# Attention shift rows: transpose and placement into `q_back` moved from TensorE and ScalarE to VectorE and GpSimd

A Trainium2 kernel in raw Bass, reviewed for correctness before it was run.

## The reference

~~~python
import numpy as np
import jax
import jax.numpy as jnp
def _softmax(x, axis=-1):
    return jax.nn.softmax(x, axis=axis)
def _gelu(x):
    return jax.nn.gelu(x, approximate=True)
def _silu(x):
    return jax.nn.silu(x)
def _sigmoid(x):
    return jax.nn.sigmoid(x)
def _layernorm(x, axis=-1, eps=1e-05):
    m = jnp.mean(x, axis=axis, keepdims=True)
    v = jnp.var(x, axis=axis, keepdims=True)
    return (x - m) / jnp.sqrt(v + eps)
def _scatter_add(tgt, idx, src, axis=0):
    return tgt.at[idx].add(src)
def _segment_sum(src, seg, n):
    return jax.ops.segment_sum(src, seg, n)
kernel_name = 'mk_recurrent_d1_jaxref_r4_b70172'
def setup_inputs(seed: int=0):
    np.random.seed(seed)
    _w = jnp.asarray
    def _L0_attn_setup():
        import jax, jax.numpy as jnp
        import numpy as np
        NUM_HEADS = 16
        key = jax.random.key(seed)
        ks = jax.random.split(key, 11)
        B, S, D = (4, 256, 256)
        M = 128
        hd = D // NUM_HEADS
        s = 0.02
        return {'x': jax.random.normal(ks[0], (B, S, D), jnp.float32), 'Wq': jax.random.normal(ks[1], (D, D), jnp.float32) * s, 'bq': jax.random.normal(ks[2], (D,), jnp.float32) * s, 'Wk': jax.random.normal(ks[3], (D, D), jnp.float32) * s, 'bk': jax.random.normal(ks[4], (D,), jnp.float32) * s, 'Wv': jax.random.normal(ks[5], (D, D), jnp.float32) * s, 'bv': jax.random.normal(ks[6], (D,), jnp.float32) * s, 'Wo': jax.random.normal(ks[7], (D, D), jnp.float32) * s, 'bo': jax.random.normal(ks[8], (D,), jnp.float32) * s, 'rel_k': jax.random.normal(ks[9], (2 * M + 1, hd), jnp.float32), 'rel_v': jax.random.normal(ks[10], (2 * M + 1, hd), jnp.float32)}
    _L0_attn_in = _L0_attn_setup()
    def _L0_ffn_setup():
        import jax, jax.numpy as jnp
        import numpy as np
        D = 256
        H = 1024
        E = 8
        B, N = (2, 512)
        key = jax.random.key(seed)
        ks = jax.random.split(key, 5)
        x = jax.random.normal(ks[0], (B, N, D), dtype=jnp.float32)
        W1 = jax.random.normal(ks[1], (E, D, H), dtype=jnp.float32) / np.sqrt(D)
        W2 = jax.random.normal(ks[2], (E, H, D), dtype=jnp.float32) / np.sqrt(H)
        Wg = jax.random.normal(ks[3], (D, E), dtype=jnp.float32) / np.sqrt(D)
        bg = jax.random.normal(ks[4], (E,), dtype=jnp.float32) * 0.01
        return {'x': x, 'W1': W1, 'W2': W2, 'Wg': Wg, 'bg': bg}
    _L0_ffn_in = _L0_ffn_setup()
    _d = {'L0_attn_x': _L0_attn_in['x'], 'L0_attn_Wq': _L0_attn_in['Wq'], 'L0_attn_bq': _L0_attn_in['bq'], 'L0_attn_Wk': _L0_attn_in['Wk'], 'L0_attn_bk': _L0_attn_in['bk'], 'L0_attn_Wv': _L0_attn_in['Wv'], 'L0_attn_bv': _L0_attn_in['bv'], 'L0_attn_Wo': _L0_attn_in['Wo'], 'L0_attn_bo': _L0_attn_in['bo'], 'L0_attn_rel_k': _L0_attn_in['rel_k'], 'L0_attn_rel_v': _L0_attn_in['rel_v'], 'L0_ffn_W1': _L0_ffn_in['W1'], 'L0_ffn_W2': _L0_ffn_in['W2'], 'L0_ffn_Wg': _L0_ffn_in['Wg'], 'L0_ffn_bg': _L0_ffn_in['bg']}
    _x0 = _d['L0_attn_x']
    _d['L0_attn_x'] = jax.random.normal(jax.random.fold_in(jax.random.key(seed), 1), (2, 2048, 256), dtype=_x0.dtype)
    del _x0
    return _d
def reference(L0_attn_x, L0_attn_Wq, L0_attn_bq, L0_attn_Wk, L0_attn_bk, L0_attn_Wv, L0_attn_bv, L0_attn_Wo, L0_attn_bo, L0_attn_rel_k, L0_attn_rel_v, L0_ffn_W1, L0_ffn_W2, L0_ffn_Wg, L0_ffn_bg):
    def _L0_attn_ref(x, Wq, bq, Wk, bk, Wv, bv, Wo, bo, rel_k, rel_v):
        import jax, jax.numpy as jnp
        import numpy as np
        NUM_HEADS = 16
        B, S, D = x.shape
        H = NUM_HEADS
        hd = D // H
        M = (rel_k.shape[0] - 1) // 2
        def proj(W, b):
            return (x @ W.T + b).reshape(B, S, H, hd).transpose(0, 2, 1, 3)
        q = proj(Wq, bq)
        k = proj(Wk, bk)
        v = proj(Wv, bv)
        r = jnp.arange(S)
        idx = jnp.clip(r[None, :] - r[:, None], -M, M) + M
        rpk = rel_k[idx]
        rpv = rel_v[idx]
        content = jnp.einsum('bhqd,bhkd->bhqk', q, k)
        relative = jnp.einsum('bhqd,qkd->bhqk', q, rpk)
        scores = (content + relative) / jnp.sqrt(jnp.float32(hd))
        w = jax.nn.softmax(scores, axis=-1)
        out = jnp.einsum('bhqk,bhkd->bhqd', w, v) + jnp.einsum('bhqk,qkd->bhqd', w, rpv)
        out = out.transpose(0, 2, 1, 3).reshape(B, S, D)
        return out @ Wo.T + bo
    def _L0_ffn_ref(x, W1, W2, Wg, bg):
        import jax, jax.numpy as jnp
        import numpy as np
        D = 256
        H = 1024
        E = 8
        B, N = (2, 512)
        b, n, d = x.shape
        e = Wg.shape[1]
        xf = x.reshape(b * n, d)
        logits = xf @ Wg + bg
        one_hot = jax.nn.one_hot(jnp.argmax(logits, axis=-1), e, dtype=x.dtype)
        h = jax.nn.gelu(jnp.einsum('td,edh->eth', xf, W1), approximate=True)
        y = jnp.einsum('eth,ehd->etd', h, W2)
        out = jnp.einsum('etd,te->td', y, one_hot)
        return out.reshape(b, n, d)
    x = L0_attn_x
    xn = _layernorm(x, axis=-1)
    s = _L0_attn_ref(xn, L0_attn_Wq, L0_attn_bq, L0_attn_Wk, L0_attn_bk, L0_attn_Wv, L0_attn_bv, L0_attn_Wo, L0_attn_bo, L0_attn_rel_k, L0_attn_rel_v)
    g = _silu(_L0_ffn_ref(xn, L0_ffn_W1, L0_ffn_W2, L0_ffn_Wg, L0_ffn_bg))
    x = x + s * g
    return x
_drawn_inputs = setup_inputs
def setup_inputs(seed=0):
    import zlib
    import numpy as np
    out = dict(_drawn_inputs(seed))
    spreads = {}
    factors = {'L0_attn_Wq': 4.998,
     'L0_attn_bq': 8.0,
     'L0_attn_Wk': 8.0,
     'L0_attn_bk': 64.0,
     'L0_attn_Wv': 8.0,
     'L0_attn_bv': 25.07,
     'L0_attn_bo': 7.984,
     'L0_attn_rel_k': 4.4,
     'L0_ffn_bg': 7.518}
    for name, (base, spread) in spreads.items():
        noise = np.random.default_rng([zlib.crc32(name.encode()), seed]).standard_normal(out[name].shape)
        drawn = base * np.exp(spread * noise) if base else spread * noise
        out[name] = jnp.asarray(drawn.astype(out[name].dtype))
    for name, factor in factors.items():
        out[name] = (out[name] * factor).astype(out[name].dtype)
    return out
~~~

## The kernel before

This version passed the check below.

Parts that the change does not touch are left out, as marked.

~~~python
from contextlib import ExitStack
import concourse.bass as bass
from concourse import mybir
F32 = mybir.dt.float32
BF16 = mybir.dt.bfloat16
I32 = mybir.dt.int32
ALU = mybir.AluOpType
ACT = mybir.ActivationFunctionType
AX_X = mybir.AxisListType.X
P = 128
B, S, D = 2, 2048, 256
HEADS, HD = 16, 16
NBH = HEADS * B
NB = S // P
TILES = B * S // P
DC = D // P
M = 128
NE, FF = 8, 1024
FC = FF // P
XT = TILES + NE - 1
RING = 3
OUT_ROWS = (TILES + RING) * P
EPS = 1e-5
SCALE = HD ** -0.5
LOWEST = -3.0e38
TERMS = 3
KTERM = (2, 1, 0, 1, 0, 0)
RUNS = (3, 2, 1)
ROWS = sum(RUNS) * HD
SHIFTS = 6
ALLROWS = ROWS + SHIFTS
BAND = 3 * P
RELS = 2 * M + 1
WIN = 4 * P
NEARW = 2 * M
CH = 4
CW = S // CH
LAG_R = 14
LAG_T = 18
LAG_O = LAG_T + 5
# ... lines 41 to 60 left out
def project(nc, io, dram, con, lg_all, pos_i, expert_i):
    CT = 4
    CHUNKS = TILES // CT
    QT = 2 * CT
    PAIRS = CHUNKS // 2
    CTOK = CT * P
    HALF = HEADS // DC
    FIRST, REST = slice(0, QT), slice(QT, TILES)
    STACK_COUNT = 16 * 2 * TERMS
    with ExitStack() as ctx:
        def sb(name, shape, dt):
            return ctx.enter_context(nc.sbuf_tensor(name, shape, dt))
        def sem(name):
            return ctx.enter_context(nc.semaphore(name))
# ... lines 75 to 93 left out
        tp = [ctx.enter_context(nc.psum_tensor(f"tp{i}", [P, 512], F32)) for i in range(2)]
        pq = [ctx.enter_context(nc.psum_tensor(f"pq{i}", [P, 512], F32)) for i in range(2)]
        pv = [ctx.enter_context(nc.psum_tensor(f"pv{i}", [P, 512], F32)) for i in range(2)]
# ... lines 97 to 116 left out
        pr = ctx.enter_context(nc.psum_tensor("pr", [P, 2, TILES * NE], F32))
# ... lines 118 to 157 left out
        with nc.Block() as block:
# ... lines 159 to 217 left out
            def _(dve):
# ... lines 219 to 300 left out
                TE = [P, TILES, NE]
# ... lines 302 to 319 left out
                ET = [P, NE, TILES]
# ... lines 321 to 336 left out
                XE = [P, XT, NE]
# ... lines 338 to 341 left out
            @block.scalar
            def _(act):
                def root(part, tiles):
                    act.wait_ge(var_ready, part + 1)
                    nc.scalar.activation(std[:, tiles], var[:, tiles], ACT.Sqrt).then_inc(std_ready, 1)
                def turn(c, half):
                    wait(act, vg_mm, c * CT - CT)
                    for k in range(CT):
                        act.wait_ge(tr_mm, c * CT + k + 1)
                        nc.scalar.activation(xT[half][:, :, k * P:(k + 1) * P], tp[k % 2][:, 0:D].rearrange("p (c m) -> p c m", c=DC),
                                             ACT.Copy).then_inc(xT_evac, 1)
                def bias(c, half, stack_count, follow=True):
                    for of in range(2):
                        wait(act, stacked[of][half], stack_count)
                    for u in range(4):
                        act.wait_ge(qk_mm, c * 4 + u + 1)
                        b = bqk[:, u // 2, u % 2:u % 2 + 1]
                        nc.scalar.activation(qf[half][u][:, :], pq[u % 2][:, :], ACT.Identity, bias=b)
# ... lines 360 to 362 left out
                def second(c, half, u):
                    act.wait_ge(rest_ready, c * 4 + u + 1)
                    nc.scalar.activation(terms[half][u][:, 1, :], qf[half][u][:, :], ACT.Copy).then_inc(second_ready, 1)
                root(0, FIRST)
                act.wait_ge(w_in, 16 * 8)
                turn(0, 0)
                turn(1, 1)
# ... lines 370 to 384 left out
            def _(pe):
# ... lines 386 to 427 left out
                nc.tensor.matmul(pr[:, 0, :], before[:, :], ohv, start=True, stop=True)
                nc.tensor.matmul(pr[:, 1, :], ones[:, :], ohv, start=True, stop=True).then_inc(counts_mm, 1)
def attend(nc, io, dram, con, pos_i, slots, attn):
    with ExitStack() as ctx:
        def sb(name, shape, dt):
            return ctx.enter_context(nc.sbuf_tensor(name, shape, dt))
        def sem(name):
            return ctx.enter_context(nc.semaphore(name))
        def two(name, shape, dt):
            return [sb(f"{name}{i}", shape, dt) for i in range(2)]
        q_front = two("q_front", [ROWS, S], BF16)
# ... lines 439 to 454 left out
        lm = sb("lm", [P, CH, 3], F32)
        rmax = two("rmax", [P, NB], F32)
        negm = two("negm", [P, NB], F32)
        neg_scale = sb("neg_scale", [P, 1], F32)
        rel_ends = two("rel_ends", [P, NB, 3], F32)
        sh = sb("sh", [P, CH, 2], F32)
        shb = two("shb", [P, CH, SHIFTS], BF16)
        rden = sb("rden", [P, NB], F32)
        zero = sb("zero", [P, CH, 2], F32)
        empty = sb("empty", [P, XT, 2], I32)
        tok_i = sb("tok_i", [P, TILES, 2], I32)
        outT = pwin_T[:, 0, S - CW:S]
        v_raw = pwin_T[:, 1, S - CW:S - CW + NB * HD].rearrange("p (i d) -> p i d", d=HD)
        ps1 = [ctx.enter_context(nc.psum_tensor(f"ps1_{i}", [P, 512], F32)) for i in range(2)]
        pst = [ctx.enter_context(nc.psum_tensor(f"pst{i}", [P, 512], F32)) for i in range(2)]
        pout = ctx.enter_context(nc.psum_tensor("pout", [P, 512], F32))
        prel = ctx.enter_context(nc.psum_tensor("prel", [P, 512], F32))
        pband = ctx.enter_context(nc.psum_tensor("pband", [P, 512], F32))
        psmall = ctx.enter_context(nc.psum_tensor("psmall", [P, 512], F32))
        pnear = psmall[:, 0:NEARW]
        prow = psmall[0:SHIFTS, NEARW:512].bitcast(BF16)
        const_in = sem("const_in")
        const_set = sem("const_set")
        shift_set = sem("shift_set")
        qf_in = [sem(f"qf_in{i}") for i in range(2)]
        kf_in = [sem(f"kf_in{i}") for i in range(2)]
        back_in = [sem(f"back_in{i}") for i in range(2)]
# ... lines 482 to 491 left out
        max_link = sem("max_link")
        rmax_ready = sem("rmax_ready")
        negm_ready = sem("negm_ready")
        shift_link = sem("shift_link")
        shift_ready = sem("shift_ready")
        rows_tp = sem("rows_tp")
        rows_copied = sem("rows_copied")
        band_ready = sem("band_ready")
        prob_out = [sem(f"prob_out{r}") for r in range(4)]
        win_in = [sem(f"win_in{i}") for i in range(2)]
        st_mm = sem("st_mm")
        exp_done = sem("exp_done")
        pv_done = sem("pv_done")
# ... lines 505 to 548 left out
            return pieces(j, g, 2, 2)
        def all_pieces(j, g):
            return pieces(j, g, 0, 1)
        def near_columns(j):
            bl = band_blocks(j)
            return bl[0] * P, (bl[-1] + 1) * P
        CONSTS = 18
        with nc.Block() as block:
            @block.sync
            def _(sp):
                def step(hb, off):
                    if at_start(hb) and off == 1 - NB:
                        sp.dma_start(rv_ends[:, 0, :], io["rel_v"][0, :].partition_broadcast(P)).then_inc(const_in, 16)
                        sp.dma_start(rv_ends[:, 1, :], io["rel_v"][2 * M, :].partition_broadcast(P)).then_inc(const_in, 16)
                        sp.wait_ge(const_set, 1)
                        sp.dma_start(rv_win[:, 0, 0:HD], io["rel_v"][0:M, :]).then_inc(const_in, 16)
                        sp.dma_start(rv_win[:, 1, 0:HD], io["rel_v"][M:2 * M, :]).then_inc(const_in, 16)
                        sp.wait_ge(const_set, CONSTS + 3)
                    if off % NB == 0:
                        x = Step(hb, off + NB)
# ... lines 569 to 572 left out
                    if off % NB == 2:
                        x = Step(hb, off)
                        if x.valid:
                            wait(sp, st_mm, x.count(64, -64))
                            load_stack(q_back[x.par], q_tab, 0, x, back_in[x.par])
                            load_stack(k_left[x.par], k_tab, 1, x, back_in[x.par])
                            load_stack(k_right[x.par], k_tab, 1, x, back_in[x.par])
                    if off % NB == 4:
                        x = Step(hb, off)
                        if x.valid:
                            wait(sp, near_pv, x.count(2, -2))
                            wait(sp, v_built, x.count(1, 0))
                            sp.dma_start(v_raw, v_tab[x.n]).then_inc(v_in, 16)
                    if hb == 1 and off < TILES:
                        sp.dma_start(dram["x_s"][off * P:(off + 1) * P, 0, :], x_tok[off * P:(off + 1) * P, :]).then_inc(x_copied, 16)
                    if hb == 2 and off == 2:
                        sp.wait_ge(slots_filled, 16 * TILES)
                        sp.dma_start(slots[:, :, :], dram["slots"].rearrange("(t p) k -> p t k", p=P)).then_inc(slots_in, 16)
                    if off % CH != 1:
# ... lines 592 to 600 left out
                    if x.valid:
                        sp.wait_ge(rel_out[r], x.count(16, 16))
                        wait(sp, bandT_mm, x.count(16, min(4 * r + 5, NB) - 32))
                        wait(sp, prob_out[r], x.count(16, -16))
                        s0, s1 = 4 * r + (r == 0), 4 * r + 4 - (r == 3)
# ... lines 606 to 611 left out
                    if z.valid:
                        sp.wait_ge(prob_out[z.r], z.count(16, 16))
                        wait(sp, winT_mm, z.count(16, 4 * z.r + 4 - 8))
                        sp.dma_start(pwin[z.r % 2][:, :, :], sheared(dram["band_p"], z.par, 4 * z.r, 4, BAND, BAND + 1, 0, NEARW)).then_inc(win_in[z.r % 2], 16)
                    x = Step(hb, off + LAG_R - 3)
                    r = x.r
                    if x.valid:
                        sp.wait_ge(sides_done, x.count(4, r + 1))
                        wait(sp, rel_in[x.par][r], x.count2(32 if r in (0, 3) else 16, 0))
                        sp.dma_start(dram["rel"][x.par, 4 * r:4 * r + 4].rearrange("s p w -> p s w"), rel[r % 2][:, :, :]).then_inc(rel_out[r], 16)
                q_tab, k_tab, v_tab = dram["q_terms"], dram["k_terms"], dram["v"]
# ... lines 623 to 637 left out
            def _(pool):
                pool.memset(rv_win[:, :, :], 0.0).then_inc(const_set, 1)
                pool.memset(zero[:, :, :], 0.0).then_inc(const_set, 1)
                pool.memset(part[:, :, :, :], LOWEST).then_inc(const_set, 1)
                for p in range(2):
                    pool.memset(rel_ends[p][:, :, :], 0.0).then_inc(const_set, 1)
                    pool.memset(rel[p][:, :, 0:1], 0.0).then_inc(const_set, 1)
                    pool.memset(band[p][:, 0, 0:P], 0.0).then_inc(const_set, 1)
                    pool.memset(band[p][:, NB - 1, BAND - P:BAND], 0.0).then_inc(const_set, 1)
                    for v in (v_far[0][p], v_far[1][p]):
                        pool.memset(v[:, :, HD:HD + 1], 1.0)
                        pool.memset(v[:, :, HD + 1:32], 0.0).then_inc(const_set, 1)
                pool.memset(left_mask[:, :], 1.0).then_inc(const_set, 1)
                pool.memset(rv_left[:, :], 0.0).then_inc(const_set, 1)
                pool.memset(neg_scale[:, :], -SCALE).then_inc(const_set, 1)
                pool.wait_ge(const_set, CONSTS)
                pool.affine_select(out=left_mask[:, :], in_=left_mask[:, :], compare_op=ALU.is_gt, fill=0.0, base=0,
                                   pattern=[[1, P]], channel_multiplier=-1).then_inc(const_set, 1)
                pool.wait_ge(const_in, 16 * 4)
                nc.gpsimd.tensor_tensor(rv_left[:, 0:HD], rv_ends[:, 0, :], rv_ends[:, 1, :], ALU.subtract).then_inc(const_set, 1)
                nc.gpsimd.tensor_tensor(rv_win[:, :, 0:HD], rv_win[:, :, 0:HD], rv_ends[:, :, :], ALU.subtract).then_inc(const_set, 1)
                pool.wait_ge(const_set, CONSTS + 3)
                zero_sides = zero[:, :, :].unsqueeze(3).to_broadcast([P, CH, 2, M - 1])
                def copied(dst, src):
                    return nc.gpsimd.tensor_tensor(dst, src, zero[:, :, :], ALU.add)
                def step(hb, off):
                    w = Step(hb, off - LAG_T - 1)
                    if w.valid:
                        pool.wait_ge(bandT_evac, w.count(16, w.s + 1))
                        if w.s == 0:
                            wait(pool, all_pv, w.count(1, 0))
                        own = probs_T[w.s % 2][:, w.s * P:(w.s + 1) * P]
                        nc.gpsimd.tensor_tensor(left_T[:, w.s, :], own, left_mask[:, :], ALU.mult).then_inc(left_ready, 1)
                    y = Step(hb, off - 4)
                    if off % CH == 0 and y.valid:
                        g = y.count(4, y.r)
                        k = y.count(20, 5 * y.r)
                        four = slice(4 * y.r, 4 * y.r + 4)
                        t = shb[y.r % 2][:, :, :].rearrange("p g (k t) -> p g k t", k=2)
                        pool.wait_ge(rmax_ready, g + 1)
                        wait(pool, rows_tp, y.count(4, y.r - 1))
                        nc.gpsimd.tensor_tensor(sh[:, :, :], rel_ends[y.par][:, four, 0:2],
                                                rmax[y.par][:, four].unsqueeze(2).to_broadcast([P, CH, 2]), ALU.subtract).then_inc(shift_link, 1)
                        pool.wait_ge(shift_link, k + 1)
                        copied(t[:, :, :, 0], sh[:, :, :]).then_inc(shift_link, 1)
                        pool.wait_ge(shift_link, k + 2)
                        nc.gpsimd.tensor_tensor(sh[:, :, :], sh[:, :, :], t[:, :, :, 0], ALU.subtract).then_inc(shift_link, 1)
                        pool.wait_ge(shift_link, k + 3)
                        copied(t[:, :, :, 1], sh[:, :, :]).then_inc(shift_link, 1)
                        pool.wait_ge(shift_link, k + 4)
                        nc.gpsimd.tensor_tensor(sh[:, :, :], sh[:, :, :], t[:, :, :, 1], ALU.subtract).then_inc(shift_link, 1)
                        pool.wait_ge(shift_link, k + 5)
                        copied(t[:, :, :, 2], sh[:, :, :]).then_inc(shift_ready, 1)
                        wait(pool, band_ready, y.count(16, 4 * y.r + 4 - 32))
                        nc.gpsimd.tensor_tensor(negm[y.par][:, four], rmax[y.par][:, four], neg_scale[:, 0:1].to_broadcast([P, CH]),
                                                ALU.mult).then_inc(negm_ready, 1)
                    x = Step(hb, off + LAG_R - 3)
                    if off % CH == 1 and x.valid:
# ... lines 696 to 698 left out
                        sides = rel[x.r % 2][:, :, :].rearrange("p g (b w) -> p g b w", w=M)[:, :, 0:4:3, 1:M]
                        nc.gpsimd.tensor_tensor(sides, ends.unsqueeze(3).to_broadcast([P, CH, 2, M - 1]), zero_sides, ALU.add).then_inc(sides_done, 1)
                    z = Step(hb, off)
                    if off % NB == 9 and z.valid:
                        pool.wait_ge(v_in, z.count(16, 16))
                        wait(pool, all_pv, z.count(1, -1))
                        for k in range(2):
                            ins = nc.gpsimd.tensor_tensor(v_far[k][z.par][:, :, 0:HD], v_raw,
                                                          rv_ends[:, k, :].unsqueeze(1).to_broadcast([P, NB, HD]), ALU.add)
                        ins.then_inc(v_built, 1)
                    if at_start(hb) and off == 0:
                        pool.iota(empty[:, :, 0].rearrange("p (a r) -> p a r", r=RING), pattern=[[0, XT // RING], [P, RING]], base=TILES * P,
# ... lines 711 to 714 left out
                        pool.wait_ge(tok_set, 4)
                        pool.dma_start(dram["slots"].rearrange("(t p) k -> p t k", p=P), empty[:, :, :]).then_inc(slots_set, 16)
                    if hb == 1 and off < TILES:
                        if off == 0:
                            pool.wait_ge(slots_set, 16)
                        pool.indirect_dma_start(out=dram["slots"][:, :], out_offset=bass.IndirectOffsetOnAxis(ap=pos_i[:, off:off + 1], axis=0),
                                                in_=tok_i[:, off, :], in_offset=None).then_inc(slots_filled, 16)
                loop(step)
            @block.tensor
            def _(pe):
                def step(hb, off):
                    a = Step(hb, off)
                    t = Step(hb, off - LAG_T)
                    x = Step(hb, off + LAG_R)
                    w = Step(hb, off - LAG_T - 1)
                    y = Step(hb, off - 6)
                    o = Step(hb, off - LAG_O)
                    ended = Step(hb, off - LAG_T - 2)
                    def shift_rows():
                        pe.wait_ge(shift_ready, y.count(4, y.r + 1))
                        wait(pe, rows_copied, y.count(4, y.r))
                        if w.valid:
                            wait(pe, winT_evac, w.count(16, w.s + 1))
                        for g in range(CH):
                            mm = nc.tensor.transpose(prow[0:SHIFTS, g * P:(g + 1) * P], shb[y.r % 2][:, g, :], con["ident_bf"][:, :])
                        mm.then_inc(rows_tp, 1)
                    def turn_back():
                        pe.wait_ge(out_evac, o.count(1, 1))
                        wait(pe, norm_done, o.count(1, 0))
                        wait(pe, r_evac, x.count(16, x.s + 1) if x.valid else NBH * 16)
                        for r in range(CH):
                            mm = nc.tensor.transpose(prel[:, r * P:(r + 1) * P], pwin_T[:, 0, S - CW + r * P:S - CW + (r + 1) * P], con["ident"][:, :])
# ... lines 747 to 757 left out
                    def key_values():
                        if w.s == 0:
                            pe.wait_ge(v_built, w.count(1, 1))
                            wait(pe, out_evac, w.count(1, 0))
                        pe.wait_ge(exp_done, w.count(64, 4 * w.s + 4))
# ... lines 763 to 772 left out
                    if t.valid and t.s == 0:
                        if at_start(hb) and t.n == 0:
                            pe.wait_ge(shift_set, 8)
                            pe.wait_ge(const_set, CONSTS + 3)
                        pe.wait_ge(back_in[t.par], t.count2(144, 144))
                        pe.wait_ge(rows_copied, t.count(4, 3))
                    for u in range(CH):
                        if a.valid:
# ... lines 781 to 786 left out
                        if t.valid:
                            wait(pe, exp_done, t.count(64, 4 * t.s + u - 1))
                            if t.s == 0 and u == CH - 1:
                                pe.wait_ge(rows_copied, t.count(4, 4))
                            for kind, c0, c1 in far_pieces(t.s, u):
                                k = dict(right=k_right, left=k_left)[kind][t.par]
                                mm = nc.tensor.matmul(pst[u % 2][:, c0:c1], k[:, t.s * P:(t.s + 1) * P], q_back[t.par][:, u * CW + c0:u * CW + c1],
                                                      start=True, stop=True)
                            mm.then_inc(st_mm, 1)
                        if u == 0 and ended.s == NB - 1 and ended.valid:
                            pe.wait_ge(left_ready, ended.count(16, 16))
                            left_values().then_inc(all_pv, 1)
                        if u == 1 and x.valid:
                            if x.s == 0:
                                pe.wait_ge(qf_in[x.par], x.count2(48, 48))
                            wait(pe, r_evac, x.count(16, x.s))
                            if t.s == LAG_O - LAG_T:
                                wait(pe, norm_done, t.count(1, 0))
                            nc.tensor.matmul(prel[:, 0:RELS], q_front[x.par][:, x.s * P:(x.s + 1) * P], con["rel_k"][:, :], start=True, stop=True).then_inc(r_mm, 1)
                        if u == 1 and off % CH == 2 and y.valid:
                            shift_rows()
                        if u == (2 if w.s == 0 else 1) and w.valid:
                            key_values()
                        if u >= 2 and w.s == NB - 1 and w.valid:
                            pe.wait_ge(winT_evac, w.count(16, 16))
                            near_values(u - 2).then_inc(near_pv, 1)
                        if u == 2 and o.s == NB - 1 and o.valid:
                            turn_back()
                    if t.valid:
# ... lines 816 to 819 left out
                            b = t.s - i + 1
                            mm = nc.tensor.transpose(pband[:, (i - t.s + 1) * P:(i - t.s + 2) * P], band[t.par][:, i, b * P:(b + 1) * P], con["ident"][:, :])
                        mm.then_inc(bandT_mm, 1)
                        if t.g == 0:
                            pe.wait_ge(win_in[t.r % 2], t.count(32, 16 * (t.r // 2 + 1)))
                        wait(pe, winT_evac, t.count(16, t.s))
                        if off % CH == 2 and y.valid:
                            pe.wait_ge(rows_copied, y.count(4, y.r + 1))
                        for b in range(2):
                            mm = nc.tensor.transpose(pnear[:, b * P:(b + 1) * P], pwin[t.r % 2][:, t.g, b * P:(b + 1) * P], con["ident"][:, :])
                        mm.then_inc(winT_mm, 1)
                loop(step)
            @block.vector
            def _(dve):
                for p in range(2):
                    nc.vector.memset(k_left[p][ROWS:ALLROWS, :], 0.0).then_inc(shift_set, 1)
                    nc.vector.memset(k_right[p][ROWS:ALLROWS, :], 1.0).then_inc(shift_set, 1)
                dve.wait_ge(shift_set, 4)
                for p in range(2):
                    nc.vector.memset(k_left[p][ROWS:ROWS + 3, :], 1.0).then_inc(shift_set, 1)
                    nc.vector.memset(k_right[p][ROWS:ROWS + 3, :], 0.0).then_inc(shift_set, 1)
                dve.wait_ge(const_set, CONSTS + 3)
                def step(hb, off):
                    a = Step(hb, off)
                    i = a.s
                    w = Step(hb, off - LAG_T - 1)
                    last = Step(hb, off - 1)
                    four = slice(4 * last.r, 4 * last.r + 4)
                    links = last.count(8, 2 * last.r)
                    def piece_maxima():
                        dve.wait_ge(s1_used, last.count(64, 16 * last.r + 16))
                        nc.vector.tensor_reduce(lm[:, :, :], part[:, four, :, :], AX_X, ALU.max).then_inc(max_link, 1)
                    def add_relative():
                        dve.wait_ge(max_link, links + 1)
                        dve.wait_ge(ends_done, last.count(4, last.r + 1))
                        nc.vector.tensor_tensor(lm[:, :, :], lm[:, :, :], rel_ends[last.par][:, four, :], ALU.add).then_inc(max_link, 1)
                    def row_maxima():
                        dve.wait_ge(max_link, links + 2)
                        wait(dve, negm_ready, last.count(4, last.r + 1 - 8))
                        nc.vector.tensor_reduce(rmax[last.par][:, four], lm[:, :, :], AX_X, ALU.max).then_inc(rmax_ready, 1)
                    maxima = (piece_maxima, add_relative, row_maxima)
                    def window():
                        dve.wait_ge(winT_mm, w.count(16, w.s + 1))
                        if w.s == 0:
                            wait(dve, near_pv, w.count(2, 0))
                        if w.s == NB - CH:
                            wait(dve, back_mm, w.count(1, 0))
                            if Step(hb, off - LAG_T - 1 + NB).valid:
                                dve.wait_ge(v_built, w.count(1, 2))
                        nc.vector.tensor_copy(pwin_T[:, :, w.s * P:(w.s + 1) * P], pnear.rearrange("p (b c) -> p b c", b=2)).then_inc(winT_evac, 1)
                    for u in range(CH):
                        if a.valid and a.g == 0 and u == 0:
                            dve.wait_ge(rel_in[a.par][a.r], a.count2(32 if a.r in (0, 3) else 16, 32 if a.r in (0, 3) else 16))
                        if a.valid:
                            dve.wait_ge(s1_mm, a.count(64, 4 * a.s + u + 1))
# ... lines 875 to 877 left out
                            for kind, sel in [(kind, sel) for kind, sel in parts if sel]:
# ... lines 879 to 883 left out
                                    ins = nc.vector.tensor_tensor_reduce(dst, src, dst, 1.0, LOWEST, ALU.add, ALU.max, peak)
                                else:
                                    ins = nc.vector.tensor_reduce(peak, src, AX_X, ALU.max)
                            ins.then_inc(s1_used, 1)
                        if u == 0 and w.valid:
                            window()
                        if last.valid and last.g == CH - 1 and u < 3:
                            maxima[u]()
                    o = Step(hb, off - LAG_O)
                    if o.s == NB - 1 and o.valid:
                        back = prel[:, :].rearrange("p (r g d) -> p r g d", r=CH, g=CH)
                        rv = rden[:, :].rearrange("p (r g) -> p r g", r=CH)
                        dve.wait_ge(back_mm, o.count(1, 1))
                        nc.vector.reciprocal(rv, back[:, :, :, HD]).then_inc(den_ready, 1)
                        dve.wait_ge(den_ready, o.count(1, 1))
                        dst = attn[:, o.n, :, :].rearrange("p (g r) d -> p r g d", g=CH)
                        nc.vector.tensor_tensor(dst, back[:, :, :, 0:HD], rv.unsqueeze(3).to_broadcast([P, CH, CH, HD]), ALU.mult).then_inc(norm_done, 1)
                loop(step)
            @block.scalar
            def _(act):
                def step(hb, off):
                    ended = Step(hb, off - LAG_T - 2)
                    x = Step(hb, off + LAG_R)
                    t = Step(hb, off - LAG_T)
                    y = Step(hb, off - 5)
                    shifted = Step(hb, off - 6)
                    w = Step(hb, off - LAG_T - 1)
                    def finished():
                        act.wait_ge(all_pv, ended.count(1, 1))
                        nc.scalar.activation(outT, pout[:, :], ACT.Copy).then_inc(out_evac, 1)
                    def near_keys():
                        c0, c1 = near_columns(w.s)
                        b0 = (w.s - 1) * P
                        act.wait_ge(bandT_mm, w.count(16, w.s + 1))
                        nc.scalar.activation(probs_T[w.s % 2][:, c0:c1], pband[:, c0 - b0:c1 - b0], ACT.Copy).then_inc(bandT_evac, 1)
                    def relative():
                        act.wait_ge(r_mm, x.count(16, x.s + 1))
                        if x.g == 0:
                            before = Step(hb, off + LAG_R - 8)
                            wait(act, rel_out[before.r], before.count(16, 16) if before.valid else 0)
                            wait(act, ends_done, x.count(4, x.r - 1))
                        nc.scalar.activation(rel[x.r % 2][:, x.g, M:M + RELS], prel[:, 0:RELS], ACT.Copy).then_inc(r_evac, 1)
                    def shift_rows():
                        act.wait_ge(rows_tp, shifted.count(4, shifted.r + 1))
                        nc.scalar.activation(q_back[shifted.par][ROWS:ALLROWS, shifted.r * CW:(shifted.r + 1) * CW], prow, ACT.Copy).then_inc(rows_copied, 1)
                    if w.valid:
                        near_keys()
                    if t.valid:
                        wait(act, pv_done, t.count(16, t.s - 1))
                        wait(act, left_ready, t.count(16, t.s - 1))
                    for u in range(CH):
                        if t.valid:
                            act.wait_ge(st_mm, t.count(64, 4 * t.s + u + 1))
                            for _, c0, c1 in far_pieces(t.s, u):
                                ins = nc.scalar.activation(probs_T[t.s % 2][:, u * CW + c0:u * CW + c1], pst[u % 2][:, c0:c1], ACT.Exp, scale=SCALE)
                            ins.then_inc(exp_done, 1)
                        if u == 0 and ended.s == NB - 1 and ended.valid:
                            finished()
                        if u == 1 and x.valid:
                            relative()
                        if u == 1 and off % CH == 2 and shifted.valid:
                            shift_rows()
                    if y.valid:
                        bl = band_blocks(y.s)
                        c0, c1 = (bl[0] - y.s + 1) * P, (bl[-1] - y.s + 2) * P
                        if y.g == 0:
                            act.wait_ge(negm_ready, y.count(4, y.r + 1))
                        nc.scalar.activation(band[y.par][:, y.s, c0:c1], band[y.par][:, y.s, c0:c1], ACT.Exp,
                                             bias=negm[y.par][:, y.s:y.s + 1], scale=SCALE).then_inc(band_ready, 1)
                loop(step)
def experts(nc, io, dram, con, attn, expert_i, slots, out):
    SG = 4
    with ExitStack() as ctx:
        def sb(name, shape, dt):
            return ctx.enter_context(nc.sbuf_tensor(name, shape, dt))
        def sem(name):
            return ctx.enter_context(nc.semaphore(name))
        def two(name, shape, dt):
            return [sb(f"{name}{i}", shape, dt) for i in range(2)]
        def ring(name, shape, dt):
# ... lines 964 to 977 left out
        px = ctx.enter_context(nc.psum_tensor("px", [P, 512], F32))
        ph = [ctx.enter_context(nc.psum_tensor(f"ph{i}", [P, 512], F32)) for i in range(2)]
        pt = [ctx.enter_context(nc.psum_tensor(f"pt{i}", [P, 512], F32)) for i in range(2)]
        py = ctx.enter_context(nc.psum_tensor("py", [P, 512], F32))
# ... lines 982 to 1013 left out
        with nc.Block() as block:
# ... lines 1015 to 1123 left out
            @block.scalar
            def _(act):
                def turn_attn(t, h):
                    wait(act, o_mm, t - 1)
                    act.wait_ge(a_tp, t + 1)
                    nc.scalar.activation(aT[h][:, :, :], pa[h][:, 0:D].rearrange("p (c m) -> p c m", c=DC), ACT.Copy).then_inc(a_evac, 1)
                for t in range(TILES):
                    turn_attn(t, t % 2)
                def hidden(T):
                    for half in range(2):
                        act.wait_ge(h_mm, T * 2 + half + 1)
                        wait(act, h_tp, T * 2 + half - 3)
                        nc.scalar.activation(hid[T % 2][:, half * 512:(half + 1) * 512], ph[half][:, :], ACT.Gelu_apprx_tanh).then_inc(gelu_done, 1)
                def tanh(T):
                    act.wait_ge(y_mm, T + 1)
                    wait(act, res_ready, T - 1)
                    nc.scalar.activation(gate[T % 2][:, :], py[:, 0:D], ACT.Tanh, scale=0.5).then_inc(tanh_done, 1)
                for T in range(XT):
# ... lines 1142 to 1146 left out
            def _(dve):
                def gather(t, h):
                    wait(dve, a_tp, t - 1)
                    nc.vector.tensor_copy(heads(at[h][:, :]), token_tile(t)).then_inc(at_ready, 1)
                def add_bias(t, h):
                    g = t // SG
                    dve.wait_ge(o_mm, t + 1)
                    if t % SG == 0:
                        wait(dve, s_out[g % 2], 16 * (g // 2))
                    nc.vector.tensor_tensor(s_rows[g % 2][:, t % SG, :], po[h][:, 0:D], bo[:, :], ALU.add).then_inc(s_ready, 1)
                gather(0, 0)
                gather(1, 1)
# ... lines 1159 to 1191 left out
def build(nc, io, out):
    def scratch(name, shape, dt):
        return nc.dram_tensor(name, shape, dt, kind="Internal").ap()
# ... lines 1195 to 1204 left out
    with ExitStack() as ctx:
        def sb(name, shape, dt):
            return ctx.enter_context(nc.sbuf_tensor(name, shape, dt))
# ... lines 1208 to 1210 left out
        with ExitStack() as early:
            lg_all = early.enter_context(nc.sbuf_tensor("lg_all", [P, TILES, NE], F32))
# ... lines 1213 to 1217 left out
_INS = ["x", "wqT", "wkT", "wvT", "wg", "bq", "bk", "bv", "bg", "rel_kT", "rel_v", "woT", "bo", "w1", "w2"]
def kernel(**inputs):
# ... lines 1220 to 1233 left out
    for name in _INS:
        arr = _np.ascontiguousarray(host[name])
        arrays[f"in_{name}_dram"] = arr
        io[name] = nc.dram_tensor(f"in_{name}_dram", arr.shape, _mybir.dt.from_np(arr.dtype), kind="ExternalInput").ap()
    out = nc.dram_tensor("out_dram", (OUT_ROWS, D), F32, kind="ExternalOutput").ap()
# ... lines 1239 to 1242 left out
~~~

## The change

The six shift terms of each four-block strip must become rows `ROWS:ALLROWS` of `q_back`. The change takes this work off TensorE, PSUM and ScalarE: `shb` is padded to 32 columns per block, VectorE transposes it in 32×32 blocks into `shT`, and GpSimd moves the four partition quadrants of `shT` into the rows with four copies. The PSUM region `prow` and the waits that protected its bank go away. Each GpSimd copy is fenced, so that nothing else is in flight on that engine around the partition-shifted moves.

~~~diff
--- before.py
+++ after.py
@@ -457,9 +457,10 @@
         negm = two("negm", [P, NB], F32)
         neg_scale = sb("neg_scale", [P, 1], F32)
         rel_ends = two("rel_ends", [P, NB, 3], F32)
         sh = sb("sh", [P, CH, 2], F32)
-        shb = two("shb", [P, CH, SHIFTS], BF16)
+        shb = two("shb", [P, CH, 32], BF16)
+        shT = sb("shT", [P, CH, 32], BF16)
         rden = sb("rden", [P, NB], F32)
         zero = sb("zero", [P, CH, 2], F32)
         empty = sb("empty", [P, XT, 2], I32)
         tok_i = sb("tok_i", [P, TILES, 2], I32)
@@ -471,9 +472,8 @@
         prel = ctx.enter_context(nc.psum_tensor("prel", [P, 512], F32))
         pband = ctx.enter_context(nc.psum_tensor("pband", [P, 512], F32))
         psmall = ctx.enter_context(nc.psum_tensor("psmall", [P, 512], F32))
         pnear = psmall[:, 0:NEARW]
-        prow = psmall[0:SHIFTS, NEARW:512].bitcast(BF16)
         const_in = sem("const_in")
         const_set = sem("const_set")
         shift_set = sem("shift_set")
         qf_in = [sem(f"qf_in{i}") for i in range(2)]
@@ -494,8 +494,9 @@
         negm_ready = sem("negm_ready")
         shift_link = sem("shift_link")
         shift_ready = sem("shift_ready")
         rows_tp = sem("rows_tp")
+        rows_link = sem("rows_link")
         rows_copied = sem("rows_copied")
         band_ready = sem("band_ready")
         prob_out = [sem(f"prob_out{r}") for r in range(4)]
         win_in = [sem(f"win_in{i}") for i in range(2)]
@@ -551,9 +552,9 @@
             return pieces(j, g, 0, 1)
         def near_columns(j):
             bl = band_blocks(j)
             return bl[0] * P, (bl[-1] + 1) * P
-        CONSTS = 18
+        CONSTS = 20
         with nc.Block() as block:
             @block.sync
             def _(sp):
                 def step(hb, off):
@@ -640,8 +641,9 @@
                 pool.memset(zero[:, :, :], 0.0).then_inc(const_set, 1)
                 pool.memset(part[:, :, :, :], LOWEST).then_inc(const_set, 1)
                 for p in range(2):
                     pool.memset(rel_ends[p][:, :, :], 0.0).then_inc(const_set, 1)
+                    pool.memset(shb[p][:, :, :], 0.0).then_inc(const_set, 1)
                     pool.memset(rel[p][:, :, 0:1], 0.0).then_inc(const_set, 1)
                     pool.memset(band[p][:, 0, 0:P], 0.0).then_inc(const_set, 1)
                     pool.memset(band[p][:, NB - 1, BAND - P:BAND], 0.0).then_inc(const_set, 1)
                     for v in (v_far[0][p], v_far[1][p]):
@@ -660,8 +662,31 @@
                 zero_sides = zero[:, :, :].unsqueeze(3).to_broadcast([P, CH, 2, M - 1])
                 def copied(dst, src):
                     return nc.gpsimd.tensor_tensor(dst, src, zero[:, :, :], ALU.add)
                 def step(hb, off):
+                    q = Step(hb, off - 6)
+                    if off % CH == 2 and q.valid:
+                        pool.wait_ge(rows_tp, q.count(4, q.r + 1))
+                        if q.r == 0:
+                            wait(pool, st_mm, q.count(64, -64))
+                        left = Step(hb, off - LAG_T - 2)
+                        if left.valid:
+                            pool.wait_ge(left_ready, left.count(16, left.s + 1))
+                        sides = Step(hb, off + LAG_R - 4)
+                        pool.wait_ge(sides_done, sides.count(4, sides.r + 1) if sides.valid else NBH * 4)
+                        if off % NB == 10:
+                            pool.wait_ge(v_built, q.count(1, 1))
+                        if hb == 0:
+                            pool.wait_ge(slots_set, 16)
+                        if hb in (1, 2):
+                            pool.wait_ge(slots_filled, 16 * (TILES if hb == 2 else min(off, TILES)))
+                        rows = q_back[q.par][ROWS:ALLROWS, q.r * CW:(q.r + 1) * CW].rearrange("p (g b c) -> p b g c", g=CH, b=P // 32)
+                        for b in range(P // 32):
+                            if b > 0:
+                                pool.wait_ge(rows_link, q.count(12, 3 * q.r + b))
+                            ins = nc.gpsimd.tensor_copy(rows[:, b], shT[32 * b:32 * b + SHIFTS, :, :])
+                            ins.then_inc(rows_link if b < P // 32 - 1 else rows_copied, 1)
+                        pool.wait_ge(rows_copied, q.count(4, q.r + 1))
                     w = Step(hb, off - LAG_T - 1)
                     if w.valid:
                         pool.wait_ge(bandT_evac, w.count(16, w.s + 1))
                         if w.s == 0:
@@ -672,9 +697,9 @@
                     if off % CH == 0 and y.valid:
                         g = y.count(4, y.r)
                         k = y.count(20, 5 * y.r)
                         four = slice(4 * y.r, 4 * y.r + 4)
-                        t = shb[y.r % 2][:, :, :].rearrange("p g (k t) -> p g k t", k=2)
+                        t = shb[y.r % 2][:, :, 0:SHIFTS].rearrange("p g (k t) -> p g k t", k=2)
                         pool.wait_ge(rmax_ready, g + 1)
                         wait(pool, rows_tp, y.count(4, y.r - 1))
                         nc.gpsimd.tensor_tensor(sh[:, :, :], rel_ends[y.par][:, four, 0:2],
                                                 rmax[y.par][:, four].unsqueeze(2).to_broadcast([P, CH, 2]), ALU.subtract).then_inc(shift_link, 1)
@@ -726,19 +751,10 @@
                     a = Step(hb, off)
                     t = Step(hb, off - LAG_T)
                     x = Step(hb, off + LAG_R)
                     w = Step(hb, off - LAG_T - 1)
-                    y = Step(hb, off - 6)
                     o = Step(hb, off - LAG_O)
                     ended = Step(hb, off - LAG_T - 2)
-                    def shift_rows():
-                        pe.wait_ge(shift_ready, y.count(4, y.r + 1))
-                        wait(pe, rows_copied, y.count(4, y.r))
-                        if w.valid:
-                            wait(pe, winT_evac, w.count(16, w.s + 1))
-                        for g in range(CH):
-                            mm = nc.tensor.transpose(prow[0:SHIFTS, g * P:(g + 1) * P], shb[y.r % 2][:, g, :], con["ident_bf"][:, :])
-                        mm.then_inc(rows_tp, 1)
                     def turn_back():
                         pe.wait_ge(out_evac, o.count(1, 1))
                         wait(pe, norm_done, o.count(1, 0))
                         wait(pe, r_evac, x.count(16, x.s + 1) if x.valid else NBH * 16)
@@ -802,10 +818,8 @@
                             wait(pe, r_evac, x.count(16, x.s))
                             if t.s == LAG_O - LAG_T:
                                 wait(pe, norm_done, t.count(1, 0))
                             nc.tensor.matmul(prel[:, 0:RELS], q_front[x.par][:, x.s * P:(x.s + 1) * P], con["rel_k"][:, :], start=True, stop=True).then_inc(r_mm, 1)
-                        if u == 1 and off % CH == 2 and y.valid:
-                            shift_rows()
                         if u == (2 if w.s == 0 else 1) and w.valid:
                             key_values()
                         if u >= 2 and w.s == NB - 1 and w.valid:
                             pe.wait_ge(winT_evac, w.count(16, 16))
@@ -822,10 +836,8 @@
                         mm.then_inc(bandT_mm, 1)
                         if t.g == 0:
                             pe.wait_ge(win_in[t.r % 2], t.count(32, 16 * (t.r // 2 + 1)))
                         wait(pe, winT_evac, t.count(16, t.s))
-                        if off % CH == 2 and y.valid:
-                            pe.wait_ge(rows_copied, y.count(4, y.r + 1))
                         for b in range(2):
                             mm = nc.tensor.transpose(pnear[:, b * P:(b + 1) * P], pwin[t.r % 2][:, t.g, b * P:(b + 1) * P], con["ident"][:, :])
                         mm.then_inc(winT_mm, 1)
                 loop(step)
@@ -843,8 +855,9 @@
                     a = Step(hb, off)
                     i = a.s
                     w = Step(hb, off - LAG_T - 1)
                     last = Step(hb, off - 1)
+                    shifted = Step(hb, off - 5)
                     four = slice(4 * last.r, 4 * last.r + 4)
                     links = last.count(8, 2 * last.r)
                     def piece_maxima():
                         dve.wait_ge(s1_used, last.count(64, 16 * last.r + 16))
@@ -857,8 +870,12 @@
                         dve.wait_ge(max_link, links + 2)
                         wait(dve, negm_ready, last.count(4, last.r + 1 - 8))
                         nc.vector.tensor_reduce(rmax[last.par][:, four], lm[:, :, :], AX_X, ALU.max).then_inc(rmax_ready, 1)
                     maxima = (piece_maxima, add_relative, row_maxima)
+                    def shift_rows():
+                        dve.wait_ge(shift_ready, shifted.count(4, shifted.r + 1))
+                        wait(dve, rows_copied, shifted.count(4, shifted.r))
+                        nc.vector.transpose(shT[:, :, :].rearrange("p g k -> p (g k)"), shb[shifted.r % 2][:, :, :].rearrange("p g k -> p (g k)")).then_inc(rows_tp, 1)
                     def window():
                         dve.wait_ge(winT_mm, w.count(16, w.s + 1))
                         if w.s == 0:
                             wait(dve, near_pv, w.count(2, 0))
@@ -886,8 +903,10 @@
                                     ins = nc.vector.tensor_reduce(peak, src, AX_X, ALU.max)
                             ins.then_inc(s1_used, 1)
                         if u == 0 and w.valid:
                             window()
+                        if u == CH - 1 and off % CH == 1 and shifted.valid:
+                            shift_rows()
                         if last.valid and last.g == CH - 1 and u < 3:
                             maxima[u]()
                     o = Step(hb, off - LAG_O)
                     if o.s == NB - 1 and o.valid:
@@ -905,9 +924,8 @@
                     ended = Step(hb, off - LAG_T - 2)
                     x = Step(hb, off + LAG_R)
                     t = Step(hb, off - LAG_T)
                     y = Step(hb, off - 5)
-                    shifted = Step(hb, off - 6)
                     w = Step(hb, off - LAG_T - 1)
                     def finished():
                         act.wait_ge(all_pv, ended.count(1, 1))
                         nc.scalar.activation(outT, pout[:, :], ACT.Copy).then_inc(out_evac, 1)
@@ -922,11 +940,8 @@
                             before = Step(hb, off + LAG_R - 8)
                             wait(act, rel_out[before.r], before.count(16, 16) if before.valid else 0)
                             wait(act, ends_done, x.count(4, x.r - 1))
                         nc.scalar.activation(rel[x.r % 2][:, x.g, M:M + RELS], prel[:, 0:RELS], ACT.Copy).then_inc(r_evac, 1)
-                    def shift_rows():
-                        act.wait_ge(rows_tp, shifted.count(4, shifted.r + 1))
-                        nc.scalar.activation(q_back[shifted.par][ROWS:ALLROWS, shifted.r * CW:(shifted.r + 1) * CW], prow, ACT.Copy).then_inc(rows_copied, 1)
                     if w.valid:
                         near_keys()
                     if t.valid:
                         wait(act, pv_done, t.count(16, t.s - 1))
@@ -940,10 +955,8 @@
                         if u == 0 and ended.s == NB - 1 and ended.valid:
                             finished()
                         if u == 1 and x.valid:
                             relative()
-                        if u == 1 and off % CH == 2 and shifted.valid:
-                            shift_rows()
                     if y.valid:
                         bl = band_blocks(y.s)
                         c0, c1 = (bl[0] - y.s + 1) * P, (bl[-1] - y.s + 2) * P
                         if y.g == 0:
~~~

## The check

The check is the build for the chip, then a run in the instruction-level simulator with its race detector on. The run must end, and the outputs must be finite and agree with the reference within bounds. The ways it can end:

A. it passes
B. a data race: two accesses to the same memory (SBUF, PSUM or DRAM) that nothing orders, a PSUM bank conflict among them
C. a semaphore race: a wait that different increments can meet, or an increment or clear that is not ordered with a wait and can change what the wait sees
D. deadlock or hang: instructions wait on each other for ever, whether the build finds the cycle, the simulator stops, or the run times out
E. NaN or inf turns up in an output or on the way
F. wrong values: finite, but they differ from the reference by more than the check allows
G. a read of memory that was never written or still holds another tile's data, or an access out of bounds
H. the build refuses the kernel: no space, an operand or instruction that the hardware rules do not allow, or a check of the builder such as low-precision accumulation
I. the chip stops the program with an error

## The review, before the run

**Layout.** `ROWS` is 6·16 = 96 and `ALLROWS` is 102. The Trainium skill's VectorE page describes the transpose as independent 32×32 blocks, so `shT[32b+k, g, c] = shb[32b+c, g, k]`. The destination view `"p (g b c) -> p b g c"` with 4·4·32 = 512 = `CW` puts that at column 128g+32b+c, which is the token. `rows[:, b]` and `shT[32*b:32*b + SHIFTS, :, :]` are both [6, 4, 32]. bf16 is only moved, so the values equal the old ones.

**Uninitialised reads.** The transpose reads all 32 columns, of which the shift chain writes six. The rest come from `pool.memset(shb[p][:, :, :], 0.0)`. The `const_set` increments are 3 + 2·7 + 3 = 20 = `CONSTS`. GpSimd and VectorE both wait for `CONSTS + 3` before their loops.

**Step alignment for strip r.** Terms are made at off = 4r+4 (`off - 4`), transposed at 4r+5 (`off - 5`, u = 3) and copied at 4r+6 (`off - 6`). All three name the same strip.

**`shb`.** VectorE waits `shift_ready` r+1, and GpSimd has already waited on the earlier two term copies. Reuse waits `rows_tp` for `y.r - 1`, so strip r-2 has been transposed. This also holds across heads: 4h-1 covers strip 2 of the previous head.

**`shT` (single buffer).** GpSimd reads after `rows_tp` r+1. VectorE overwrites after `rows_copied` reaches r strips. Only copy b = 3 raises `rows_copied`, but each copy waits for the one before through `rows_link`. That is three increments per strip and 12 per head; the waits 12h+3r+b for b = 1..3 match.

**`q_back` rows.** The write at r = 0 waits `st_mm` 64h-64, which is every matmul through head h-2, the last user of that parity. Later strips follow in GpSimd order. TensorE still waits for three strips at `t.s == 0` and for the fourth before u = 3. The stack DMAs fill rows 0–95, as before.

**GpSimd fences.**
- `left` is off-20, exactly the left product issued one step earlier.
- `sides` is off+10, the strip finished at the preceding off%4 = 1 step; once it runs out, the total is 32·4.
- `v_built` is waited one step after the off%16 = 9 build.
- In trip 1, `16*off` equals all indirect DMAs issued so far. No later one can satisfy it, so the wait is unambiguous.
- `slots_set` was issued at off 0, before the first copy at off 6.

**Deadlock.** The tightest point is TensorE at 16h+18, u = 3, which needs the copy at the head of GpSimd step 16h+18. That copy needs VectorE step 16h+17, which needs TensorE step 16h+17 and GpSimd step 16h+16. The GpSimd steps in turn need ScalarE and TensorE work no later than 16h+17. ScalarE at step n needs left products only from GpSimd step n-1. No cycle appears.

**Removed orderings.** `prow` was the other user of bank `psmall`. `pnear` keeps its own pair, `winT_mm` and `winT_evac`. ScalarE's remaining reads have direct waits: `negm_ready`, `bandT_mm`, `r_mm`, `st_mm`, `all_pv`. GpSimd's rewrite of `rel_ends` still follows `rmax_ready`. Hidden TensorE lines could have leaned on the old waits, but `exp_done` already places TensorE behind the older band exponentials.

**Space.** `shb` grows by 2·208 bytes and `shT` adds 256, so 672 bytes per partition. A rough sum of the large attention tiles plus `attn` is near 196 KiB. The Trainium skill's SBUF page gives about 208 KiB usable, so it should fit, though hidden allocations leave some doubt.

**Least trusted place.** `nc.gpsimd.tensor_copy(rows[:, b], shT[32 * b:32 * b + SHIFTS, :, :])` reads partitions from 0, 32, 64 or 96 and writes from 96. A builder rule on shifted GpSimd operands would refuse it. Both starts are quadrant-aligned with six channels, each operand takes its partitions from dim 0, and no rule in hand forbids it. The Trainium skill's GPSIMD page warns about cores reading what another core has just written; here the source is written by VectorE behind a semaphore.

A 0.83, B 0.03, C 0.01, D 0.02, E 0.005, F 0.03, G 0.01, H 0.06, I 0.005

Forecast: A

## The result

The version passed the check. It also gave the right result on a Trainium2 chip.

## An earlier try

An earlier version of this change failed with a data race:

~~~text
RaceCondition: Serialization hazard (Pool instruction with Q7 core 6 writing SBUF partitions 96-111 then Pool instruction with Q7 core 0 writing SBUF partitions 96-111): the earlier instruction is Pool instruction #112 and engine Pool is only synchronized with Pool instructions through #109 when the current instruction issues; two Q7 cores both reading, or both writing, the same 16 SBUF partitions at the same time can corrupt data and hang the Pool engine (seen on trn2 hardware). Make the Pool engine wait for the earlier instruction's completion before it issues the current one.
Earlier instruction:
I-4752 :  PL TensorTensor out=[dt.float32@rel0_set+1:[[2048, 128], [512, 4], [384, 2], [1, 127]]] in=[dt.float32@rel0_set+128:[[2048, 128], [256, 8], [0, 127]], dt.float32@zero_set:[[8, 128], [1, 8], [0, 127]]] op=AluOpType.add  update:S[sides_done]++1
Current instruction:
I-4754 :  PL TensorCopy wait:S[rows_tp]>=1 out=[dt.bfloat16@q_back0_set+196608:[[2048, 6], [128, 4], [1, 32]]] in=[dt.bfloat16@shT_set:[[128, 6], [1, 128]]] 
~~~

From that version to this one:

~~~diff
--- before.py
+++ after.py
@@ -489,18 +489,19 @@
         sides_done = sem("sides_done")
         rel_out = [sem(f"rel_out{r}") for r in range(4)]
         rel_in = [[sem(f"rel_in{p}{r}") for r in range(4)] for p in range(2)]
         max_link = sem("max_link")
         rmax_ready = sem("rmax_ready")
         negm_ready = sem("negm_ready")
         shift_link = sem("shift_link")
         shift_ready = sem("shift_ready")
         rows_tp = sem("rows_tp")
+        rows_link = sem("rows_link")
         rows_copied = sem("rows_copied")
         band_ready = sem("band_ready")
         prob_out = [sem(f"prob_out{r}") for r in range(4)]
         win_in = [sem(f"win_in{i}") for i in range(2)]
         st_mm = sem("st_mm")
         exp_done = sem("exp_done")
         pv_done = sem("pv_done")
         bandT_mm = sem("bandT_mm")
         bandT_evac = sem("bandT_evac")
@@ -661,22 +662,36 @@
                 zero_sides = zero[:, :, :].unsqueeze(3).to_broadcast([P, CH, 2, M - 1])
                 def copied(dst, src):
                     return nc.gpsimd.tensor_tensor(dst, src, zero[:, :, :], ALU.add)
                 def step(hb, off):
                     q = Step(hb, off - 6)
                     if off % CH == 2 and q.valid:
                         pool.wait_ge(rows_tp, q.count(4, q.r + 1))
                         if q.r == 0:
                             wait(pool, st_mm, q.count(64, -64))
+                        left = Step(hb, off - LAG_T - 2)
+                        if left.valid:
+                            pool.wait_ge(left_ready, left.count(16, left.s + 1))
+                        sides = Step(hb, off + LAG_R - 4)
+                        pool.wait_ge(sides_done, sides.count(4, sides.r + 1) if sides.valid else NBH * 4)
+                        if off % NB == 10:
+                            pool.wait_ge(v_built, q.count(1, 1))
+                        if hb == 0:
+                            pool.wait_ge(slots_set, 16)
+                        if hb in (1, 2):
+                            pool.wait_ge(slots_filled, 16 * (TILES if hb == 2 else min(off, TILES)))
                         rows = q_back[q.par][ROWS:ALLROWS, q.r * CW:(q.r + 1) * CW].rearrange("p (g b c) -> p b g c", g=CH, b=P // 32)
                         for b in range(P // 32):
+                            if b > 0:
+                                pool.wait_ge(rows_link, q.count(12, 3 * q.r + b))
                             ins = nc.gpsimd.tensor_copy(rows[:, b], shT[32 * b:32 * b + SHIFTS, :, :])
-                        ins.then_inc(rows_copied, 1)
+                            ins.then_inc(rows_link if b < P // 32 - 1 else rows_copied, 1)
+                        pool.wait_ge(rows_copied, q.count(4, q.r + 1))
                     w = Step(hb, off - LAG_T - 1)
                     if w.valid:
                         pool.wait_ge(bandT_evac, w.count(16, w.s + 1))
                         if w.s == 0:
                             wait(pool, all_pv, w.count(1, 0))
                         own = probs_T[w.s % 2][:, w.s * P:(w.s + 1) * P]
                         nc.gpsimd.tensor_tensor(left_T[:, w.s, :], own, left_mask[:, :], ALU.mult).then_inc(left_ready, 1)
                     y = Step(hb, off - 4)
                     if off % CH == 0 and y.valid:
~~~

## Which parts matter

Each of these was run through the same check:

- the change without its part at lines 847 to 890 (from `four = slice(4 * last.r, 4 * last.r + 4)`) of the kernel before: deadlocked ("DeadlockException: Deadlock detected! / simulate(): machine quiescent with 47 timeline(s) still parked — deadlock: /   core 0 I-2368: parked on SemWait { wait: SyncWait { sync_type: semaphore, id: 151, ant_name: Some("sides_done"), wait_mode: sem_ge_imm, wait_value: Some(6), wait_reg: None }, receive_overhead_ns: 0 }")

## Why

**GpSimd copies into one partition group.** This was the riskiest place, and the earlier try decides it. There the first `tensor_copy` read `shT` from partition 0 and wrote `q_back0` from partition 96. The detector named Q7 core 0 as the writer of partitions 96-111, while core 6 could still be writing the same group for the preceding `sides_done` product. The two instructions wrote different tensors. The hazard is two cores on one group of 16 partitions, and program order on the engine did not remove it.

The passing version adds three kinds of wait.

- **Before the copies.** GpSimd waits for `left_ready`, `sides_done`, and where due `v_built`, `slots_set` and `slots_filled`. The first copy falls at off = 6, where `sides` is off + 10 = 16. That is the strip whose product was issued at off = 5 (5 + `LAG_R - 3` = 16). The `negm` product has no wait of its own here. It is issued at off % 4 == 0, and a left or sides product always follows it before the copies. That later instruction's completion covers it, since each Q7 core works in order.
- **Between the copies.** All four write from partition 96, with sources at 0, 32, 64 and 96. Each later copy runs `pool.wait_ge(rows_link, q.count(12, 3 * q.r + b))`. Three increments per strip and twelve per head match those waits.
- **After the copies.** `pool.wait_ge(rows_copied, q.count(4, q.r + 1))` holds back the next GpSimd work.

The waits went in together. Which of them could be dropped is not run.

**`shT`, one buffer.** GpSimd reads it after `rows_tp` reaches r + 1. VectorE overwrites it only after `wait(dve, rows_copied, shifted.count(4, shifted.r))`. This is sound: only copy b = 3 raises `rows_copied`, and the other three have completed by then.

**`shb`.** VectorE waits `shift_ready` before it transposes. GpSimd rewrites a buffer after `rows_tp` for strip r - 2. The 26 unused columns are read too, and `pool.memset(shb[p][:, :, :], 0.0)` fills them. `CONSTS` rose from 18 to 20 for those two memsets. Leaving either out is not run.

**Layout.** A 32×32 block transpose puts term k of token 32b + c at partition 32b + k. The view `"p (g b c) -> p b g c"` puts it back at column 128g + 32b + c. The printed destination pattern, six partitions, step 128 by 4, then 32 contiguous, agrees.

**VectorE part left out.** The change's part at lines 847 to 890 holds the new version's only increment of `rows_tp`. In GpSimd's code order, `sides_done` reaches 5 at off = 5, and the first `rows_tp` wait stands at the head of off = 6. The sixth increment comes later, at off = 9. The sync engine at off = 9 has x at step 20, and its wait `sp.wait_ge(sides_done, x.count(4, r + 1))` asks for 6. So the parked wait in the message fits the sync engine waiting for GpSimd, which itself waits for a transpose that never comes. The message prints no engine name; this is arithmetic on the code. `Step` and `loop` are in lines left out, so their meaning is read from use.

**Not settled.** The SBUF room is shown only by the build passing. No run isolates the removal of the old `prow` waits. The pass shows that nothing the detector follows depended on them.

## On a chip

A simulator pass would leave open whether the Q7 cores really stay apart around the partition-shifted copies; the Trainium skill's GPSIMD page says consecutive Pool instructions are not a barrier, and the tool message says the clash can corrupt data and hang the engine. Here the version also gave the right result on a chip, though that run does not show that each wait is needed.

## The review in hindsight

The forecast was right. The deciding step was the list under "GpSimd fences", where each wait was matched to the last instruction of its kind issued, together with the `rows_link` count "12h+3r+b for b = 1..3".

There is one real gap. The review never says what those fences protect. Under "Least trusted place" it weighs "A builder rule on shifted GpSimd operands" and then, rightly, clears the case of a core reading what another "has just written". The hazard the earlier try hit was two cores writing partitions 96-111 at once, in different tensors. The line `nc.gpsimd.tensor_copy(rows[:, b], shT[32 * b:32 * b + SHIFTS, :, :])` hints at it: the destination stays at 96, so a core that does not own the destination may be the writer.

Without that rule the list could not be tested for completeness. The `negm` product, which has no wait of its own, is not mentioned; it is safe because a left or sides product follows it.

## What to carry to other kernels

When a GpSimd operand starts at a partition other than 0, as at 96 here, ask which core serves it, and treat every neighbouring GpSimd instruction in which a different core reads the 16-partition groups it reads, or writes the groups it writes, as unordered, even if it touches another tensor. Check that some wait covers each earlier one still in flight, on every core, and check what holds back the GpSimd work after them. When a step moves to another engine, check the new engine's increment first: with the part that holds it left out, the printed deadlock named a different semaphore from the one that was missing.
